# A change to a kernel

A Trainium2 kernel in raw Bass. Each change is traced through the code before it is run; then its result is given, and at the end why.

## The inputs

From the reference program:

~~~python
kernel_name = 'mk_seq_postln_d4_jaxref_r8_5e3ff8'
~~~

The reference program's inputs, by name, type and shape:

~~~text
L0_attn_hidden_states: float32 [1, 1024, 512]
L0_attn_up_w: float32 [128, 512]
L0_attn_gate_w: float32 [128, 512]
L0_attn_local_point: float32 [128]
L0_attn_local_approx_output: float32 [512, 128]
L0_attn_fuse_weight: float32 [512, 128, 6]
L0_attn_discount_factor: float32 [6]
L0_attn_ffn_gate_w: float32 [1248, 512]
L0_attn_ffn_up_w: float32 [1248, 512]
L0_attn_ffn_down_w: float32 [512, 1248]
L0_ffn_W_org: float32 [512, 512]
L0_ffn_lora_down: float32 [8, 512, 64]
L0_ffn_lora_up: float32 [8, 64, 512]
L0_ffn_lora_keys: float32 [8, 128]
L0_ffn_Wq: float32 [128, 512]
L1_attn_weight_qkv: float32 [6144, 512]
L1_attn_weight_proj: float32 [512, 4096]
L1_ffn_gate_w: int32 [512, 1792]
L1_ffn_gate_z: int32 [4, 1792]
L1_ffn_gate_s: float32 [4, 1792]
L1_ffn_up_w: int32 [512, 1792]
L1_ffn_up_z: int32 [4, 1792]
L1_ffn_up_s: float32 [4, 1792]
L1_ffn_down_w: int32 [1792, 512]
L1_ffn_down_z: int32 [14, 512]
L1_ffn_down_s: float32 [14, 512]
L2_attn_Win: float32 [64, 512]
L2_attn_bin: float32 [64]
L2_attn_ln1_w: float32 [4, 64]
L2_attn_ln1_b: float32 [4, 64]
L2_attn_phz_re: float32 [4, 64]
L2_attn_phz_im: float32 [4, 64]
L2_attn_lc_re: float32 [4, 64]
L2_attn_lc_im: float32 [4, 64]
L2_attn_sc_lin: float32 [4, 64]
L2_attn_ln2_w: float32 [4, 64]
L2_attn_ln2_b: float32 [4, 64]
L2_attn_W1: float32 [4, 256, 64]
L2_attn_b1: float32 [4, 256]
L2_attn_W2: float32 [4, 64, 256]
L2_attn_b2: float32 [4, 64]
L2_attn_lnl_w: float32 [64]
L2_attn_lnl_b: float32 [64]
L2_attn_Wout: float32 [512, 64]
L2_attn_bout: float32 [512]
L2_ffn_W_base: float32 [512, 512]
L2_ffn_b_base: float32 [512]
L2_ffn_A: float32 [64, 512]
L2_ffn_B: float32 [512, 64]
L2_ffn_WL: float32 [64, 512]
L2_ffn_WR: float32 [512, 64]
L3_attn_wq_w: float32 [512, 512]
L3_attn_wq_b: float32 [512]
L3_attn_wk_w: float32 [16, 512]
L3_attn_wk_b: float32 [16]
L3_attn_wv_w: float32 [16, 512]
L3_attn_wv_b: float32 [16]
L3_attn_wo_w: float32 [512, 512]
L3_attn_wo_b: float32 [512]
L3_ffn_w_gate: int32 [1376, 512]
L3_ffn_w_up: int32 [1376, 512]
L3_ffn_w_down: int32 [512, 1376]
L3_ffn_scale_gate: float32 []
L3_ffn_scale_up: float32 []
L3_ffn_scale_down: float32 []
~~~

## The kernel

This version passes the check below. Parts that the changes do not touch are left out, as marked.

~~~python
from contextlib import ExitStack
import numpy as np
import concourse.bass as bass
from concourse import mybir
F32 = mybir.dt.float32
F32R = mybir.dt.float32r
BF16 = mybir.dt.bfloat16
I32 = mybir.dt.int32
ALU = mybir.AluOpType
ACT = mybir.ActivationFunctionType
AX = mybir.AxisListType
P = 128
TOK = 1024
DIM = 512
NT = TOK // P
KC = DIM // P
HALF = 512
# ... lines 18 to 20 left out
class Chip:
    def __init__(self, nc, ctx):
        self.nc, self.ctx = nc, ctx
        self.x_tok = self.sb("x_tok", [P, NT, DIM], F32)
        self.x_feat = self.sb("x_feat", [P, KC, TOK], F32)
# ... lines 26 to 30 left out
        self.tail_sems = [self.sem(n) for n in Tail.NAMES]
# ... lines 32 to 34 left out
        self.ffn_base["loaded"] = [0, 0]
        self.tails = self.ln_count = 0
        psum = ctx.enter_context(nc.psum_tensor("psum", [P, 8, 512], F32))
        self.bank = [psum[:, i, :] for i in range(8)]
    def sb(self, name, shape, dt, ctx=None):
        return (ctx or self.ctx).enter_context(self.nc.sbuf_tensor(name, shape, dt))
    def sem(self, name):
        return self.ctx.enter_context(self.nc.semaphore(name))
class Tail:
    NAMES = ("out_ready", "out_taken", "ln_step", "var_ready", "std_ready", "normed", "transposed", "feat_ready")
    def __init__(self, chip, out_bank, tr_bank, last=False):
        self.c, self.out_bank, self.tr_bank, self.last = chip, out_bank, tr_bank, last
        (self.out_ready, self.out_taken, self.ln_step, self.var_ready, self.std_ready, self.normed,
         self.transposed, self.feat_ready) = chip.tail_sems
        self.base = NT * chip.tails
        chip.tails += 1
    def dve(self, dve, t, bias=None):
        c, nc = self.c, self.c.nc
        row = c.x_tok[:, t, :]
        def step(ins):
            c.ln_count += 1
            ins.then_inc(self.ln_step, 1)
            dve.wait_ge(self.ln_step, c.ln_count)
        dve.wait_ge(self.out_ready, self.base + t + 1)
        if bias is None:
            nc.vector.tensor_tensor(row, row, self.out_bank[t % 2][:, :], ALU.add).then_inc(self.out_taken, 1)
            dve.wait_ge(self.out_taken, self.base + t + 1)
        else:
            nc.vector.tensor_tensor(row, row, self.out_bank[t % 2][:, :], ALU.add).then_inc(self.out_taken, 1)
            dve.wait_ge(self.out_taken, self.base + t + 1)
            step(nc.vector.tensor_tensor(row, row, bias[:, :], ALU.add))
        step(nc.vector.bn_stats(c.stats[:, t, :], row))
        nc.vector.bn_aggr(c.mean_var[:, t, :], c.stats[:, t, :]).then_inc(self.var_ready, 1)
        dve.wait_ge(self.std_ready, self.base + t + 1)
        step(nc.vector.reciprocal(c.rstd[:, t:t + 1], c.std[:, t:t + 1]))
        nc.vector.tensor_scalar(row, row, c.mean_var[:, t, 0:1], c.rstd[:, t:t + 1],
                                ALU.subtract, ALU.mult).then_inc(self.normed, 1)
# ... lines 72 to 76 left out
    def act_copy(self, act, t):
# ... lines 78 to 80 left out
        nc.scalar.copy(c.x_feat[:, :, t * P:(t + 1) * P], src).then_inc(self.feat_ready, 1)
    def act(self, act):
        for t in range(NT):
            self.act_std(act, t)
            if t and not self.last:
                self.act_copy(act, t - 1)
        if not self.last:
            self.act_copy(act, NT - 1)
            act.wait_ge(self.feat_ready, self.base + NT)
    def pe(self, pe, t):
        c, nc = self.c, self.c.nc
# ... lines 92 to 98 stand in the diff
                                      c.x_tok[:, t, k * P:(k + 1) * P], c.ident[:, :])
        ins.then_inc(self.transposed, 1)
def each_tile(eng, tiles, body):
    body(0, 0, True)
    body(1, 1, True)
    if tiles >= 4:
        with eng.Fori(1, tiles // 2) as i:
            body(2 * i, 0, False)
# ... lines 107 to 122 stand in the diff
            nc.gpsimd.memset(c.ident[:, :], 0.0).then_inc(zeroed, 1)
            pool.wait_ge(zeroed, 1)
            nc.gpsimd.affine_select(out=c.ident[:, :], in_=c.ident[:, :], compare_op=ALU.not_equal, fill=1.0,
                                    base=0, pattern=[[-1, P]], channel_multiplier=1).then_inc(ready, 1)
# ... lines 127 to 133 stand in the diff
    width = up_width + (DIM if quantised else 0)
    per = -(-tiles // 2)
    groups = (range(0, per), range(per, tiles))
    with ExitStack() as own:
        def sb(n, shape, dt, scope=own):
            return c.sb(f"{name}_{n}", shape, dt, scope)
        def sem(n):
            return c.sem(f"{name}_{n}")
        w_down = sb("w_down", [P, tiles, DIM], F32)
        hidden = sb("hidden", [P, tiles, TOK], F32)
        with ExitStack() as up_stage:
# ... lines 145 to 148 left out
            if zeros is not None:
                z_int = sb("z_int", [P, width], I32, up_stage)
                s_all = sb("s_all", [P, width], F32, up_stage)
            if scale is not None:
                sc = sb("sc", [P, 3], F32, up_stage)
            gate = sb("gate", [P, HALF], F32, up_stage)
        wd = sb("wd", [P, 2, tiles, DIM], F32R)
        part_h = sb("part_h", [P, 2, 2, per, P], F32R)
        g_bank, u_bank = c.bank[0:2], c.bank[2:4]
        tail = Tail(c, c.bank[4:6], c.bank[6:8], last is not None)
        base = c.ffn_base
        (x_hi, x_lo, w_hi, w_lo, gate_done, up_done, gated, product, wd_hi, wd_lo, h_hi, h_lo, h_used,
         dequantised) = c.ffn_sems
        loaded = c.ffn_loaded
        if not quantised:
            down_loaded = sem("down_loaded")
        if zeros is not None:
            zs_loaded, centred = sem("zs_loaded"), sem("centred")
        if scale is not None:
            scale_loaded = sem("scale_loaded")
        if last is not None:
            stored = sem("stored")
        def split_h(engine, t, g, part):
            src = hidden[:, groups[g].start:groups[g].stop, t * P:(t + 1) * P]
            n, u = len(groups[g]), 2 * t + g
            if part == 0:
                if t and g == 0:
                    engine.wait_ge(h_used, base["h_used"] + t)
                elif t:
# ... lines 178 to 187 left out
                else:
                    engine.wait_ge(wd_hi, base["wd_hi"] + f + 1)
                    nc.vector.tensor_tensor(wd[:, 1, f, :], w_down[:, f, :], wd[:, 0, f, :].bitcast(F32),
                                            ALU.subtract).then_inc(wd_lo, 1)
# ... lines 192 to 197 stand in the diff
                def load(f, slot, first):
                    if not first:
                        sp.wait_ge(w_lo, base["w_lo"] + f - 1)
                    sp.dma_start(w_int[:, slot, :], weights[f]).then_inc(loaded[slot], 16)
                    if zeros is not None:
                        if not (first and slot == 0):
                            sp.wait_ge(dequantised, base["dequantised"] + f)
                        sp.dma_start(z_int[:, :], zeros[f].partition_broadcast(P)).then_inc(zs_loaded, 16)
                        sp.dma_start(s_all[:, :], scales[f].partition_broadcast(P)).then_inc(zs_loaded, 16)
                    if first and slot == 1 and extra_loads is not None:
                        extra_loads(sp)
                    if first and slot == 1 and not quantised:
                        sp.dma_start(w_down[:, :, :], down).then_inc(down_loaded, 16)
                each_tile(sp, tiles, load)
                if last is not None:
                    for t in range(NT):
                        sp.wait_ge(tail.normed, tail.base + t + 1)
                        sp.dma_start(last[t], c.x_tok[:, t, :]).then_inc(stored, 16)
                    sp.wait_ge(stored, 16 * NT)
            @block.tensor
            def _(pe):
                if extra_pe is not None:
                    extra_pe[0](pe)
                def gate_and_up(f, slot, first):
                    pe.wait_ge(w_lo, base["w_lo"] + f + 1)
                    for half in range(2):
# ... lines 224 to 227 left out
                        for which, bank, done in ((0, g_bank, gate_done), (1, u_bank, up_done)):
                            for k in range(KC):
                                at = (which * KC + k) * P
                                for n, (w_part, x_part) in enumerate(PASSES):
                                    ins = nc.tensor.matmul(bank[half][:, :], w_up[:, slot, w_part, at:at + P],
                                                           x[:, x_part, k, half * HALF:(half + 1) * HALF],
# ... lines 234 to 236 left out
                for t in range(NT):
                    if t >= 2:
                        pe.wait_ge(tail.out_taken, tail.base + t - 1)
                    if extra_pe is not None:
                        extra_pe[1](pe, t, tail.out_bank[t % 2])
                    for g in range(2):
                        pe.wait_ge(h_lo, base["h_lo"] + 2 * t + g + 1)
                        for f in groups[g]:
                            if t == 0:
                                pe.wait_ge(wd_lo, base["wd_lo"] + f + 1)
                            for n, (h_part, w_part) in enumerate(PASSES):
                                ins = nc.tensor.matmul(tail.out_bank[t % 2][:, :],
                                                       part_h[:, g, h_part, f - groups[g].start, :],
                                                       wd[:, w_part, f, :],
                                                       start=f == 0 and n == 0 and extra_pe is None,
                                                       stop=f == tiles - 1 and n == 2)
                        ins.then_inc(h_used if g == 0 else tail.out_ready, 1)
                        if g == 0 and t:
                            tail.pe(pe, t - 1)
                tail.pe(pe, NT - 1)
            @block.scalar
# ... lines 258 to 263 stand in the diff
                        act.wait_ge(dequantised, base["dequantised"] + f + 1)
                    else:
                        act.wait_ge(loaded[slot], base["loaded"][slot] + 8 * (f - slot) + 16)
                    if not first:
# ... lines 268 to 280 left out
                if extra_act is not None:
                    extra_act(act)
# ... lines 283 to 300 left out
                if not tail.last:
                    tail.act_copy(act, NT - 1)
                    act.wait_ge(tail.feat_ready, tail.base + NT)
            @block.vector
            def _(dve):
                if scale is not None:
                    dve.wait_ge(scale_loaded, 16 * len(scale))
                def split_w_up(f, slot, first):
                    if zeros is not None:
                        dve.wait_ge(loaded[slot], base["loaded"][slot] + 8 * (f - slot) + 16)
# ... lines 311 to 318 left out
                    elif quantised:
                        dve.wait_ge(loaded[slot], base["loaded"][slot] + 8 * (f - slot) + 16)
                        for i in range(2):
                            at = slice(i * KC * P, (i + 1) * KC * P)
# ... lines 323 to 329 left out
                def multiply(f):
                    for half in range(2):
                        dve.wait_ge(gated, base["gated"] + 2 * f + half + 1)
                        dve.wait_ge(up_done, base["up_done"] + 2 * f + half + 1)
                        nc.vector.tensor_tensor(hidden[:, f, half * HALF:(half + 1) * HALF], gate[:, :],
# ... lines 335 to 339 left out
                for half in range(2):
                    dve.wait_ge(x_hi, base["x_hi"] + half + 1)
                    cols = slice(half * HALF, (half + 1) * HALF)
                    nc.vector.tensor_tensor(x[:, 1, :, cols], c.x_feat[:, :, cols], x[:, 0, :, cols].bitcast(F32),
                                            ALU.subtract).then_inc(x_lo, 1)
                split_w_up(1, 1, True)
                if extra_dve is not None:
                    extra_dve(dve)
# ... lines 348 to 365 left out
    for slot in range(2):
        base["loaded"][slot] += 16 * len(range(slot, tiles, 2))
def gradient_ffn(c, a):
    nc = c.nc
    G, GRAD_ORDER_MIN, THD = 6, 4, 2.5
    tiles = a["L0_w"].shape[0]
    with ExitStack() as own:
        def sb(n, shape):
            return c.sb(f"series_{n}", shape, F32, own)
        with ExitStack() as before_terms:
            w_proj = c.sb("series_w_proj", [P, 2, KC, P], F32, before_terms)
        terms = sb("terms", [P, G + 1, TOK])
        w_fuse = sb("w_fuse", [P, G + 1, DIM])
        delta, keep = sb("delta", [P, TOK]), sb("keep", [P, TOK])
        point, disc = sb("point", [P, 1]), sb("disc", [P, G])
        diff, ratio = sb("diff", [P, G]), sb("ratio", [P, G])
# ... lines 382 to 397 stand in the diff
                                               start=k == 0, stop=k == KC - 1)
            ins.then_inc(projected, 1)
        def series(pe, t, bank):
            if t == 0:
                pe.wait_ge(fuse_loaded, 16)
                pe.wait_ge(step, G + 5)
            for m in range(G + 1):
                nc.tensor.matmul(bank[:, :], terms[:, m, t * P:(t + 1) * P], w_fuse[:, m, :],
# ... lines 406 to 409 left out
        def make_terms(dve):
            count = 0
            def then(ins):
                nonlocal count
                count += 1
                ins.then_inc(step, 1)
                dve.wait_ge(step, count)
# ... lines 417 to 420 left out
            for half in range(2):
                cols = slice(half * HALF, (half + 1) * HALF)
                nc.vector.tensor_copy(terms[:, 0, cols], c.bank[4 + half][:, :])
                then(nc.vector.tensor_scalar(delta[:, cols], c.bank[6 + half][:, :], point[:, 0:1], None,
                                             ALU.subtract))
            then(nc.vector.tensor_scalar(keep[:, :], delta[:, :], THD, None, ALU.is_le))
            then(nc.vector.scalar_tensor_tensor(keep[:, :], delta[:, :], -THD, keep[:, :], ALU.is_ge, ALU.mult))
            dve.wait_ge(ratio_ready, 1)
            for m in range(1, G + 1):
                then(nc.vector.scalar_tensor_tensor(terms[:, m, :], terms[:, m - 1, :], ratio[:, m - 1:m],
# ... lines 431 to 450 stand in the diff
        def sem(n):
            return c.sem(f"lora_{n}")
        w_org, w_eff = sb("w_org", [P, KC, DIM]), sb("w_eff", [P, KC, DIM])
        down, up, up_c = sb("down", [P, RC, DIM]), sb("up", [P, RC, DIM]), sb("up_c", [P, RC, DIM])
        wq, keys = sb("wq", [P, KC, K]), sb("keys", [P, E])
        mean, q, q_wide = sb("mean", [P, KC]), sb("q", [P, 1]), sb("q_wide", [P, P])
# ... lines 457 to 463 stand in the diff
        delta_ready, eff_ready, step = sem("delta"), sem("eff"), sem("step")
        with nc.Block() as block:
            @block.sync
            def _(sp):
                sp.dma_start(wq[:, :, :], a["L0_wq"]).then_inc(q_loaded, 16)
                sp.dma_start(keys[:, :], a["L0_keys"]).then_inc(q_loaded, 16)
# ... lines 470 to 478 stand in the diff
                pe.wait_ge(mean_ready, 1)
                for k in range(KC):
                    ins = nc.tensor.matmul(c.bank[0][:, 0:1], wq[:, k, :], mean[:, k:k + 1],
                                           start=k == 0, stop=k == KC - 1)
                ins.then_inc(q_ready, 1)
                pe.wait_ge(wide_ready, 1)
                nc.tensor.matmul(c.bank[1][:, 0:E], q_wide[:, :], keys[:, :], start=True, stop=True)\
                    .then_inc(scores_ready, 1)
                pe.wait_ge(w_loaded, 48)
                pe.wait_ge(coeff_ready, 1)
                for i in range(KC):
                    for r in range(RC):
                        ins = nc.tensor.matmul(c.bank[i][:, :], down[:, r, i * P:(i + 1) * P], up_c[:, r, :],
                                               start=r == 0, stop=r == RC - 1)
                    ins.then_inc(delta_ready, 1)
                pe.wait_ge(eff_ready, KC)
                for t in range(NT):
# ... lines 496 to 508 stand in the diff
                def then(ins):
                    nonlocal count
                    count += 1
                    ins.then_inc(step, 1)
                    dve.wait_ge(step, count)
                then(nc.vector.tensor_reduce(mean[:, :], c.x_feat[:, :, :], AX.X, ALU.add))
                nc.vector.tensor_scalar(mean[:, :], mean[:, :], 1.0 / TOK, None, ALU.mult).then_inc(mean_ready, 1)
                dve.wait_ge(q_ready, 1)
                then(nc.vector.tensor_copy(q[:, :], c.bank[0][:, 0:1]))
# ... lines 518 to 520 left out
                then(nc.vector.tensor_reduce(top[:, :], c.bank[1][:, 0:E], AX.X, ALU.max))
                nc.vector.tensor_scalar(neg[:, :], top[:, :], -(K ** -0.5), None, ALU.mult).then_inc(top_ready, 1)
                dve.wait_ge(e_ready, 1)
                then(nc.vector.tensor_reduce(total[:, :], e[:, :], AX.X, ALU.add))
# ... lines 525 to 527 left out
                for r in range(RC):
                    for h in range(P // R):
                        rows, expert = slice(h * R, (h + 1) * R), r * (P // R) + h
                        ins = nc.vector.tensor_scalar(up_c[rows, r, :], up[rows, r, :],
                                                      coeff[rows, expert:expert + 1], None, ALU.mult)
                ins.then_inc(coeff_ready, 1)
                for i in range(KC):
                    dve.wait_ge(delta_ready, i + 1)
                    nc.vector.tensor_tensor(w_eff[:, i, :], w_org[:, i, :], c.bank[i][:, :], ALU.add)\
# ... lines 537 to 600 stand in the diff
    with ExitStack() as own:
        def sb(n, shape):
            return c.sb(f"two_{n}", shape, F32, own)
        def sem(n):
            return c.sem(f"two_{n}")
        base, w_eff, bias = sb("base", [P, KC, DIM]), sb("w_eff", [P, KC, DIM]), sb("bias", [P, DIM])
        low, high = sb("low", [R, 2, DIM]), sb("high", [R, 2, DIM])
        low_sum, high_sum = sb("low_sum", [R, DIM]), sb("high_sum", [R, DIM])
        tail = Tail(c, c.bank[4:6], c.bank[6:8])
        loaded, summed, delta_ready, eff_ready = sem("loaded"), sem("summed"), sem("delta"), sem("eff")
        base_loaded = sem("base_loaded")
        with nc.Block() as block:
            @block.sync
            def _(sp):
                sp.dma_start(low[:, :, :], a["L2_low"]).then_inc(loaded, 16)
                sp.dma_start(high[:, :, :], a["L2_high"]).then_inc(loaded, 16)
                sp.dma_start(base[:, :, :], a["L2_base"]).then_inc(base_loaded, 16)
                sp.dma_start(bias[:, :], a["L2_bias"].partition_broadcast(P)).then_inc(base_loaded, 16)
            @block.tensor
            def _(pe):
                pe.wait_ge(summed, 2)
                for i in range(KC):
                    nc.tensor.matmul(c.bank[i][:, :], low_sum[:, i * P:(i + 1) * P], high_sum[:, :],
                                     start=True, stop=True).then_inc(delta_ready, 1)
                pe.wait_ge(eff_ready, KC)
                for t in range(NT):
                    product_tiles(c, pe, tail, w_eff, t)
                    if t:
                        tail.pe(pe, t - 1)
                tail.pe(pe, NT - 1)
            @block.scalar
            def _(act):
                tail.act(act)
            @block.vector
            def _(dve):
                dve.wait_ge(loaded, 32)
                for pair, total in ((low, low_sum), (high, high_sum)):
                    nc.vector.tensor_tensor(total[:, :], pair[:, 0, :], pair[:, 1, :], ALU.add).then_inc(summed, 1)
                dve.wait_ge(base_loaded, 32)
                for i in range(KC):
                    dve.wait_ge(delta_ready, i + 1)
                    nc.vector.scalar_tensor_tensor(w_eff[:, i, :], c.bank[i][:, :], SCALING, base[:, i, :],
                                                   ALU.mult, ALU.add).then_inc(eff_ready, 1)
                for t in range(NT):
                    tail.dve(dve, t, bias)
C_DIM, C_DEPTH, C_FF = 64, 4, 256
class Rotation:
    LEVELS = 10
    def __init__(self, c, own):
# ... lines 650 to 654 left out
        self.other = c.sb("rot_other", [P, C_DEPTH, TOK // 2], F32, own)
        self.tmp = c.sb("rot_tmp", [P, C_DEPTH, TOK // 2], F32, own)
        self.par = c.sb("rot_par", [P, 4, C_DEPTH], F32, own)
        self.turn = c.sb("rot_turn", [P, self.LEVELS, 2, C_DEPTH], F32, own)
        self.small = c.sb("rot_small", [P, 8, C_DEPTH], F32, own)
        self.sign = c.sb("rot_sign", [P, 1], F32, own)
        self.loaded, self.step = c.sem("rot_loaded"), c.sem("rot_step")
# ... lines 662 to 664 left out
    def load(self, sp, a):
        sp.dma_start(self.par[:, :, :], a["L2_par"]).then_inc(self.loaded, 16)
    def act(self, act):
        nc, small = self.c.nc, self.small
        act.wait_ge(self.size_ready, 1)
        nc.scalar.activation(small[:, 5, :], small[:, 4, :], ACT.Sqrt).then_inc(self.root_ready, 1)
        act.wait_ge(self.size_ready, 2)
        nc.scalar.activation(self.decay[:, :], small[:, 6, :], ACT.Tanh).then_inc(self.decay_ready, 1)
    def dve(self, dve):
# ... lines 674 to 682 left out
        dve.wait_ge(self.loaded, 16)
# ... lines 684 to 687 left out
        then(tt(length, big, zero, ALU.add))
# ... lines 689 to 694 left out
        tt(size, size, root, ALU.add).then_inc(self.size_ready, 1)
# ... lines 696 to 715 left out
    def pool(self, pool):
        nc, wave, other, tmp = self.c.nc, self.wave, self.other, self.tmp
        count = 0
        def then(ins):
            nonlocal count
            count += 1
            ins.then_inc(self.step, 1)
            pool.wait_ge(self.step, count)
        mul = nc.gpsimd.tensor_tensor
        for half, (re, im, sign) in enumerate(((1.0, 0.0, 1.0), (0.0, 1.0, -1.0))):
# ... lines 726 to 741 left out
        pool.wait_ge(self.loaded, 16)
# ... lines 743 to 747 left out
def conv_stack(c, a):
    nc, rot = c.nc, c.rot
    FT = C_FF // P
    LOW = C_DIM
    with ExitStack() as own:
        def sb(n, shape):
            return c.sb(f"conv_{n}", shape, F32, own)
        def sem(n):
            return c.sem(f"conv_{n}")
# ... lines 757 to 759 left out
        cols, col, last_cols = sb("cols", [P, C_DEPTH, 4 + FT]), sb("col", [P, 4 + FT]), sb("last_cols", [LOW, 2])
# ... lines 761 to 770 left out
        tail = Tail(c, c.bank[4:6], c.bank[6:8])
        tr_bank, half_bank, ff_bank = c.bank[0:2], (c.bank[2], c.bank[7]), c.bank[3:7]
        HT = NT // 2
        loaded, const = sem("loaded"), sem("const")
        step, h_in = sem("step"), sem("h_in")
# ... lines 776 to 781 left out
        with nc.Block() as block:
            @block.sync
            def _(sp):
                for dst, src in ((w_in, "C_in"), (w_out, "C_out"), (w1_all, "C_w1"), (w2, "C_w2"), (cols, "C_cols"),
                                 (last_cols, "C_last")):
                    sp.dma_start(dst[:], a[src]).then_inc(loaded, 16)
                for i, src in enumerate(("C_b2", "C_sc")):
                    part = rows[:, i * C_DEPTH:(i + 1) * C_DEPTH, :]
                    sp.dma_start(part, a[src].partition_broadcast(P)).then_inc(loaded, 16)
                sp.dma_start(rows[:, 2 * C_DEPTH, :], a["C_bin"].partition_broadcast(P)).then_inc(loaded, 16)
                sp.dma_start(out_bias[:, :], a["C_bout"].partition_broadcast(P)).then_inc(loaded, 16)
            @block.gpsimd
            def _(pool):
# ... lines 795 to 803 left out
                pool.wait_ge(loaded, LOADS)
# ... lines 805 to 813 left out
                def prepare(i, first):
# ... lines 815 to 819 left out
                    nc.gpsimd.tensor_copy(col[:, :], cols[:, i, :]).then_inc(col_ready, 1)
# ... lines 821 to 827 left out
            def _(pe):
                pe.wait_ge(loaded, LOADS)
# ... lines 830 to 882 left out
            def _(act):
                act.wait_ge(loaded, LOADS)
# ... lines 885 to 906 left out
            def _(dve):
                state_of = {"count": 0, "base": 0}
                def then(ins):
                    state_of["count"] += 1
                    ins.then_inc(step, 1)
                    dve.wait_ge(step, state_of["base"] + state_of["count"])
# ... lines 913 to 919 left out
                def norm(n, copies):
                    for half in range(2):
# ... lines 922 to 927 left out
                        ts(var[:, at], total[:, at], 1.0 / LOW, EPS, ALU.mult, ALU.add).then_inc(var_ready, 1)
# ... lines 929 to 934 left out
                dve.wait_ge(loaded, LOADS)
                dve.wait_ge(rot.half_ready, 1)
                dve.wait_ge(rot.decay_ready, 1)
# ... lines 938 to 942 left out
                with dve.Fori(0, C_DEPTH) as i:
                    state_of["count"], state_of["base"] = PRE, STEPS * i
                    norm(2 * i, 2)
                    for half in range(2):
# ... lines 947 to 953 left out
                        tt(back[:, part], state[:, part], rot.wave[:, i, part], ALU.mult).then_inc(back_ready, 1)
# ... lines 955 to 973 left out
def attention_plan():
# ... lines 975 to 983 left out
    plan, pending, step, value_lag = [], [], 0, 5
# ... lines 985 to 1036 left out
def causal_attention(c, a):
# ... lines 1038 to 1043 left out
    with ExitStack() as own:
        def sb(n, shape, dt=F32, scope=own):
            return c.sb(f"mqa_{n}", shape, dt, scope)
        def sem(n):
            return c.sem(f"mqa_{n}")
        wq, wo = sb("wq", [P, KC, DIM]), sb("wo", [P, KC, DIM])
# ... lines 1050 to 1065 left out
        w_loaded, wo_loaded, const = sem("w_loaded"), sem("wo_loaded"), sem("const")
# ... lines 1067 to 1070 left out
        max_ready, max_taken, step = sem("max_ready"), sem("max_taken"), sem("step")
# ... lines 1072 to 1078 left out
        def cols(t):
            return slice(t * P, (t + 1) * P)
        with nc.Block() as block:
            @block.sync
            def _(sp):
                for dst, src in ((wq, "A_wq"), (wk, "A_wk"), (bq, "A_bq"), (bk, "A_bk")):
                    sp.dma_start(dst[:], a[src]).then_inc(w_loaded, 16)
                sp.dma_start(wo[:, :, :], a["A_wo"]).then_inc(wo_loaded, 16)
                sp.dma_start(bo[:, :], a["A_bo"].partition_broadcast(P)).then_inc(wo_loaded, 16)
                for m in range(KC):
                    sp.wait_ge(q_split, 2 * m + 2)
                    for j in range(4):
                        src = slice(32 * j, 32 * j + 32)
                        for slot, part in enumerate((q_hi, q_hi, q_lo)):
                            sp.dma_start(stack[32 * slot:32 * slot + 32, 4 * m + j, :].bitcast(F32),
                                         part[src, m % 2, :].bitcast(F32))\
                                .then_inc(stacked[m], 16)
                for event in plan:
                    if event[0] == "shift_rows":
                        i = event[1]
                        sp.wait_ge(turn_taken, turn_use[event] + 1)
                        sp.dma_start(stack[SPLIT:SHIFTED, :, cols(order[i])].bitcast(F32), rows[:, i % 2, :].bitcast(F32))\
                            .then_inc(rows_sent[i % 2], 16)
            @block.gpsimd
            def _(pool):
                nc.gpsimd.memset(ident_b[:, :], 0.0)
                nc.gpsimd.memset(hide_k[:, :], 0.0)
                nc.gpsimd.memset(hide_q[:, :, :], 0.0).then_inc(const, 1)
                pool.wait_ge(const, 1)
                nc.gpsimd.affine_select(out=ident_b[:, :], in_=ident_b[:, :], compare_op=ALU.not_equal, fill=1.0,
                                        base=0, pattern=[[-1, P]], channel_multiplier=1)
                nc.gpsimd.affine_select(out=hide_k[:, :], in_=hide_k[:, :], compare_op=ALU.is_ge, fill=HIDE,
                                        base=0, pattern=[[-1, P]], channel_multiplier=1)
                nc.gpsimd.affine_select(out=hide_q[:, :, :], in_=hide_q[:, :, :], compare_op=ALU.is_ge, fill=HIDE,
                                        base=0, pattern=[[0, 4], [1, P]], channel_multiplier=-1).then_inc(const, 1)
            @block.tensor
            def _(pe):
# ... lines 1116 to 1141 left out
                for event in plan:
# ... lines 1143 to 1202 left out
                    elif kind == "project":
                        if i == 0:
                            pe.wait_ge(wo_loaded, 32)
# ... lines 1206 to 1216 left out
            def _(act):
                act.wait_ge(w_loaded, 64)
                for head in range(2):
                    for half in range(2):
                        part, bank = slice(half * HALF, (half + 1) * HALF), c.bank[4 + 2 * head + half]
# ... lines 1222 to 1234 left out
                for event in plan:
# ... lines 1236 to 1266 left out
                    elif kind == "feat":
                        act.wait_ge(feat_turned, i + 1)
                        nc.scalar.copy(c.x_feat[:, :, cols(qt)], turn_bank.rearrange("p (k n) -> p k n", k=KC))\
                            .then_inc(turn_taken, 1)
            @block.vector
            def _(dve):
                count = 0
                def then(ins):
                    nonlocal count
                    count += 1
                    ins.then_inc(step, 1)
                    dve.wait_ge(step, count)
                tt, ts, stt = nc.vector.tensor_tensor, nc.vector.tensor_scalar, nc.vector.scalar_tensor_tensor
                last = slice(SPLIT, SHIFTED)
# ... lines 1281 to 1284 left out
                mid = slice(32, 64)
                for head in range(2):
                    for half in range(2):
                        part, bank = slice(half * HALF, (half + 1) * HALF), c.bank[4 + 2 * head + half]
                        dve.wait_ge(k_rounded, 2 * head + half + 1)
                        stt(keys[mid, head, part], bank[mid, :], bk[mid, head:head + 1],
                            keys[mid, head, part].bitcast(F32), ALU.add, ALU.subtract).then_inc(k_split, 1)
                for n in range(2 * KC):
                    m, half = divmod(n, 2)
                    part = slice(half * HALF, (half + 1) * HALF)
                    dve.wait_ge(q_rounded, n + 1)
                    stt(q_lo[:, m % 2, part], c.bank[n % 4], bq[:, m:m + 1],
                        q_hi[:, m % 2, part].bitcast(F32), ALU.add, ALU.subtract).then_inc(q_split, 1)
                dve.wait_ge(v_turned, 1)
                nc.vector.tensor_copy(v[:, :, :], c.bank[4][:, 0:NT * 2 * HD].rearrange("p (t d) -> p t d", t=NT))\
# ... lines 1300 to 1302 left out
                for event in plan:
                    kind, i = event[0], event[1]
                    qt = order[i]
                    row = c.x_tok[:, qt, :]
                    segments = -(-(qt + 1) * P // HALF)
                    if kind == "max":
                        _, _, n, heads, lo, width = event
                        dve.wait_ge(max_ready, n + 1)
                        nc.vector.tensor_reduce(top[:, i % 2, lo // HALF, heads[0]:heads[-1] + 1],
# ... lines 1312 to 1314 left out
                    elif kind == "shift":
# ... lines 1316 to 1328 left out
                    elif kind == "heads":
# ... lines 1330 to 1342 left out
                    elif kind == "project":
                        dve.wait_ge(out_ready, i + 1)
                        if i == 0:
                            dve.wait_ge(wo_loaded, 32)
                        tt(row, row, turn_bank, ALU.add).then_inc(turn_taken, 1)
                        dve.wait_ge(turn_taken, turn_use[event] + 1)
                        then(tt(row, row, bo[:, :], ALU.add))
                        then(nc.vector.bn_stats(c.stats[:, qt, :], row))
                        nc.vector.bn_aggr(c.mean_var[:, qt, :], c.stats[:, qt, :]).then_inc(var_ready, 1)
                    elif kind == "norm":
                        dve.wait_ge(std_ready, i + 1)
# ... lines 1354 to 1389 stand in the diff
            conv_stack(c, a)
        if "L2_ffn" in LAYERS:
            two_loras(c, a)
        if "L3_attn" in LAYERS:
            causal_attention(c, a)
        swiglu(c, "L3_ffn", a["L3_w"].shape[0], a["L3_w"],
               scale=[a["L3_scale_gate"], a["L3_scale_up"], a["L3_scale_down"]], last=out_rows)
def up_tiles(w, tiles):
    w = np.asarray(w)
    w = np.pad(w, ((0, 0), (0, tiles * P - w.shape[1])))
    return w.reshape(KC, P, tiles, P).transpose(2, 1, 0, 3).reshape(tiles, P, KC * P)
def down_tiles(w, tiles):
    w = np.asarray(w)
    return np.pad(w, ((0, tiles * P - w.shape[0]), (0, 0))).reshape(tiles, P, w.shape[1])
def chunks(w):
    return w.reshape(-1, P, w.shape[1]).transpose(1, 0, 2)
def layout(v):
    v = {k: np.asarray(x) for k, x in v.items()}
    x = np.asarray(v["L0_attn_hidden_states"])[0]
    a = {"x_tok": x, "x_feat": x.T}
    a["L1_w"] = np.concatenate([up_tiles(v["L1_ffn_gate_w"], 14), up_tiles(v["L1_ffn_up_w"], 14),
                                down_tiles(v["L1_ffn_down_w"], 14)], 2)
    for n, k in (("z", "z"), ("s", "s")):
        g, u, d = (np.asarray(v[f"L1_ffn_{w}_{k}"]) for w in ("gate", "up", "down"))
        cols = lambda m: m.reshape(KC, 14, P).transpose(1, 0, 2).reshape(14, KC * P)
        a["L1_" + n] = np.concatenate([cols(g), cols(u), d], 1)
# ... lines 1416 to 1419 left out
    a["L0_w"] = np.concatenate([up_tiles(v["L0_attn_ffn_gate_w"].T, 10), up_tiles(v["L0_attn_ffn_up_w"].T, 10)], 2)
    a["L0_down"] = down_tiles(v["L0_attn_ffn_down_w"].T, 10).transpose(1, 0, 2)
    a["L0_proj"] = np.stack([chunks(v["L0_attn_up_w"].T), chunks(v["L0_attn_gate_w"].T)], 1)
# ... lines 1423 to 1427 left out
    a["L0_lora_down"] = chunks(v["L0_ffn_lora_down"].transpose(0, 2, 1).reshape(DIM, DIM))
    a["L0_up"] = chunks(v["L0_ffn_lora_up"].reshape(DIM, DIM))
    a["L0_wq"] = chunks(v["L0_ffn_Wq"].T)
    a["L0_keys"] = v["L0_ffn_lora_keys"].T
    qkv = v["L1_attn_weight_qkv"].reshape(8, 6, P, DIM)
    a["L1_wv"] = qkv[:, 5].transpose(1, 0, 2)
    a["L1_wo"] = v["L1_attn_weight_proj"].reshape(DIM, 8, 4, P).transpose(1, 3, 2, 0)
    k_w, k_b = v["L3_attn_wk_w"].T, v["L3_attn_wk_b"]
    wk, bk = np.zeros((DIM, 2, P), k_w.dtype), np.zeros((P, 2), k_b.dtype)
# ... lines 1437 to 1459 left out
def kernel(**inputs):
# ... lines 1461 to 1464 left out
    args = {k[3:]: nc.dram_tensor(k, v.shape, mybir.dt.from_np(v.dtype), kind="ExternalInput").ap()
            for k, v in arrays.items()}
    out = nc.dram_tensor("out_0_dram", (TOK, DIM), F32, kind="ExternalOutput").ap()
    build(nc, args, out)
    r = run_bass_kernel_spmd(nc, [arrays], core_ids=[0])
    return r.results[0]["out_0_dram"].reshape(1, TOK, DIM)
~~~

## The check

Each version is built for the chip and then run in the instruction-level simulator with its race detector on. The run must end, and the outputs must be finite and agree with the reference within bounds. A version can fail by a data race, a semaphore race, a deadlock, NaN or inf, wrong values, a read of memory that it has not written, or a refusal by the build. The simulator fills memory that was never written with NaN and refuses most reads of bytes that still belong to an earlier tile. The race detector takes semaphore waits and drains, with what follows from them, as order. Queue order serves between TensorE's matmuls and transposes, except in the row-tile case below; on another engine it does not order a compute instruction's write after an earlier compute instruction's read, whatever the distance. It also counts as data races, when nothing orders them, two engines on one PSUM bank and 32-partition quadrant, reads included; two matmuls from different row tiles of one tiling mode into one bank and quadrant; and two Pool instructions in which different Q7 cores both read or both write the same 16 partitions, the cores being counted from each operand's start partition. A wait on an engine's compute instruction covers its earlier compute instructions. Most reads of SBUF or PSUM bytes last written under another tensor's name are refused, padding included.

## Change 1, to the kernel above

~~~diff
--- before.py
+++ after.py
@@ -92,7 +92,7 @@
         if self.last:
             return
         pe.wait_ge(self.normed, self.base + t + 1)
-        if t >= 2:
+        if t + self.base >= 2:
             pe.wait_ge(self.feat_ready, self.base + t - 1)
         for k in range(KC):
             ins = nc.tensor.transpose(self.tr_bank[t % 2][:, k * P:(k + 1) * P],
@@ -107,16 +107,11 @@
             body(2 * i + 1, 1, False)
     if tiles % 2:
         body(tiles - 1, 0, False)
-def setup(c, x_tok_dram, x_feat_dram):
+def setup(c):
     nc = c.nc
     c.eps = c.sb("eps", [P, 1], F32)
-    loaded, ready, zeroed = c.sem("x_loaded"), c.sem("const_ready"), c.sem("ident_zeroed")
+    ready, zeroed = c.sem("const_ready"), c.sem("ident_zeroed")
     with nc.Block() as block:
-        @block.sync
-        def _(sp):
-            sp.dma_start(c.x_feat[:, :, :], x_feat_dram.rearrange("(k p) n -> p k n", p=P)).then_inc(loaded, 16)
-            sp.dma_start(c.x_tok[:, :, :], x_tok_dram.rearrange("(t p) n -> p t n", p=P)).then_inc(loaded, 16)
-            sp.wait_ge(loaded, 32)
         @block.gpsimd
         def _(pool):
             nc.gpsimd.memset(c.eps[:, :], EPS)
@@ -127,7 +122,7 @@
             pool.wait_ge(ready, 1)
 PASSES = ((0, 0), (0, 1), (1, 0))
 def swiglu(c, name, tiles, weights, zeros=None, scales=None, scale=None, down=None, last=None,
-           extra_loads=None, extra_dve=None, extra_pe=None, extra_act=None):
+           x_loaded=None, first_loads=None, extra_loads=None, extra_dve=None, extra_pe=None, extra_act=None):
     nc = c.nc
     quantised = down is None
     up_width = 2 * KC * P
@@ -192,6 +187,8 @@
         with nc.Block() as block:
             @block.sync
             def _(sp):
+                if first_loads is not None:
+                    first_loads(sp)
                 if scale is not None:
                     for i, s in enumerate(scale):
                         sp.dma_start(sc[:, i:i + 1], s.partition_broadcast(P)).then_inc(scale_loaded, 16)
@@ -258,6 +255,8 @@
             def _(act):
                 for half in range(2):
                     cols = slice(half * HALF, (half + 1) * HALF)
+                    if x_loaded is not None:
+                        act.wait_ge(x_loaded[half], 16)
                     nc.scalar.copy(x[:, 0, :, cols], c.x_feat[:, :, cols]).then_inc(x_hi, 1)
                 def split_w_up(f, slot, first):
                     if quantised:
@@ -382,16 +381,24 @@
         proj_loaded, small_loaded = c.sem("series_proj_loaded"), c.sem("series_small_loaded")
         fuse_loaded, projected = c.sem("series_fuse_loaded"), c.sem("series_projected")
         diff_ready, ratio_ready = c.sem("series_diff_ready"), c.sem("series_ratio_ready")
-        step = c.sem("series_step")
+        step, tok_loaded = c.sem("series_step"), c.sem("x_tok_loaded")
+        x_loaded = [c.sem(f"x_loaded{half}") for half in range(2)]
+        def stream(sp):
+            sp.dma_start(w_proj[:, :, :, :], a["L0_proj"]).then_inc(proj_loaded, 16)
+            for half in range(2):
+                cols = slice(half * HALF, (half + 1) * HALF)
+                sp.dma_start(c.x_feat[:, :, cols], a["x_feat"].rearrange("(k p) n -> p k n", p=P)[:, :, cols])\
+                    .then_inc(x_loaded[half], 16)
         def loads(sp):
-            sp.dma_start(w_proj[:, :, :, :], a["L0_proj"]).then_inc(proj_loaded, 16)
             sp.dma_start(point[:, :], a["L0_point"]).then_inc(small_loaded, 16)
             sp.dma_start(disc[:, :], a["L0_disc"].partition_broadcast(P)).then_inc(small_loaded, 16)
             sp.dma_start(w_fuse[:, :, :], a["L0_fuse"]).then_inc(fuse_loaded, 16)
+            sp.dma_start(c.x_tok[:, :, :], a["x_tok"].rearrange("(t p) n -> p t n", p=P)).then_inc(tok_loaded, 16)
         def project(pe):
             pe.wait_ge(proj_loaded, 16)
-            for which in range(2):
-                for half in range(2):
+            for half in range(2):
+                pe.wait_ge(x_loaded[half], 16)
+                for which in range(2):
                     for k in range(KC):
                         ins = nc.tensor.matmul(c.bank[4 + 2 * which + half][:, :], w_proj[:, which, k, :],
                                                c.x_feat[:, k, half * HALF:(half + 1) * HALF],
@@ -431,20 +438,23 @@
                                                     delta[:, :], ALU.mult, ALU.mult))
                 if m == GRAD_ORDER_MIN + 1:
                     then(nc.vector.tensor_tensor(terms[:, m, :], terms[:, m, :], keep[:, :], ALU.mult))
-        swiglu(c, "L0_attn", tiles, a["L0_w"], down=a["L0_down"], extra_loads=loads, extra_dve=make_terms,
+            dve.wait_ge(tok_loaded, 16)
+        swiglu(c, "L0_attn", tiles, a["L0_w"], down=a["L0_down"], x_loaded=x_loaded, first_loads=stream,
+               extra_loads=loads, extra_dve=make_terms,
                extra_pe=(project, series), extra_act=ratios)
 def product_tiles(c, pe, tail, w, t, chunks=KC):
     nc = c.nc
-    if t >= 2:
+    if t + tail.base >= 2:
         pe.wait_ge(tail.out_taken, tail.base + t - 1)
     for k in range(chunks):
         ins = nc.tensor.matmul(tail.out_bank[t % 2][:, :], c.x_feat[:, k, t * P:(t + 1) * P], w[:, k, :],
                                start=k == 0, stop=k == chunks - 1)
     ins.then_inc(tail.out_ready, 1)
-def merged_lora(c, a):
+def lora_then_single_key(c, a):
     nc = c.nc
     E, R, K = 8, 64, P
     RC = E * R // P
+    KV, PER, SLOTS = 8, 4, 4
     with ExitStack() as own:
         def sb(n, shape):
             return c.sb(f"lora_{n}", shape, F32, own)
@@ -457,7 +467,12 @@
         top, neg, e, total, inv, coeff = (sb("top", [P, 1]), sb("neg", [P, 1]), sb("e", [P, E]),
                                           sb("total", [P, 1]), sb("inv", [P, 1]), sb("coeff", [P, E]))
         ones = sb("ones", [P, P])
+        wv, wo = sb("wv", [P, KV, DIM]), sb("wo", [P, SLOTS, PER, DIM])
+        pair, wo_sum, w_values = sb("pair", [P, 2, DIM]), sb("wo_sum", [P, KV, DIM]), sb("w_values", [P, KC, DIM])
         tail = Tail(c, c.bank[4:6], c.bank[6:8])
+        tail_values = Tail(c, c.bank[4:6], c.bank[6:8])
+        wv_loaded, wo_loaded = sem("wv_loaded"), [sem(f"wo_loaded{g}") for g in range(SLOTS)]
+        paired, summed, merged, values_ready = sem("paired"), sem("summed"), sem("merged"), sem("values_ready")
         w_loaded, q_loaded = sem("w_loaded"), sem("q_loaded")
         ones_ready, mean_ready, q_ready, wide_ready = sem("ones"), sem("mean"), sem("q"), sem("wide")
         scores_ready, top_ready, e_ready, coeff_ready = sem("scores"), sem("top"), sem("e"), sem("coeff")
@@ -470,9 +485,16 @@
                 sp.dma_start(up[:, :, :], a["L0_up"]).then_inc(w_loaded, 16)
                 sp.dma_start(down[:, :, :], a["L0_lora_down"]).then_inc(w_loaded, 16)
                 sp.dma_start(w_org[:, :, :], a["L0_org"]).then_inc(w_loaded, 16)
+                c.rot.load(sp, a)
+                sp.dma_start(wv[:, :, :], a["L1_wv"]).then_inc(wv_loaded, 16)
+                for g in range(KV):
+                    if g >= SLOTS:
+                        sp.wait_ge(paired, g - SLOTS + 1)
+                    sp.dma_start(wo[:, g % SLOTS, :, :], a["L1_wo"][g]).then_inc(wo_loaded[g % SLOTS], 16)
             @block.gpsimd
             def _(pool):
                 nc.gpsimd.memset(ones[:, :], 1.0).then_inc(ones_ready, 1)
+                c.rot.pool(pool)
             @block.tensor
             def _(pe):
                 pe.wait_ge(q_loaded, 32)
@@ -496,13 +518,32 @@
                     product_tiles(c, pe, tail, w_eff, t)
                     if t:
                         tail.pe(pe, t - 1)
-                tail.pe(pe, NT - 1)
+                pe.wait_ge(wv_loaded, 16)
+                for g in range(KV):
+                    pe.wait_ge(summed, g + 1)
+                    for i in range(KC):
+                        ins = nc.tensor.matmul(c.bank[i][:, :], wv[:, g, i * P:(i + 1) * P], wo_sum[:, g, :],
+                                               start=g == 0, stop=g == KV - 1)
+                        if g == KV - 1:
+                            ins.then_inc(merged, 1)
+                    if g == 1:
+                        tail.pe(pe, NT - 1)
+                pe.wait_ge(tail.feat_ready, tail.base + NT)
+                for t in range(NT):
+                    if t == 0:
+                        pe.wait_ge(values_ready, KC)
+                    product_tiles(c, pe, tail_values, w_values, t)
+                    if t:
+                        tail_values.pe(pe, t - 1)
+                tail_values.pe(pe, NT - 1)
             @block.scalar
             def _(act):
                 act.wait_ge(top_ready, 1)
                 nc.scalar.activation(e[:, :], c.bank[1][:, 0:E], ACT.Exp, bias=neg[:, 0:1], scale=K ** -0.5)\
                     .then_inc(e_ready, 1)
                 tail.act(act)
+                c.rot.act(act)
+                tail_values.act(act)
             @block.vector
             def _(dve):
                 count = 0
@@ -537,64 +578,20 @@
                         .then_inc(eff_ready, 1)
                 for t in range(NT):
                     tail.dve(dve, t)
-def single_key_attention(c, a):
-    nc = c.nc
-    KV, PER = 8, 4
-    with ExitStack() as own:
-        def sb(n, shape):
-            return c.sb(f"single_{n}", shape, F32, own)
-        def sem(n):
-            return c.sem(f"single_{n}")
-        wv, wo = sb("wv", [P, KV, DIM]), sb("wo", [P, KV, PER, DIM])
-        pair, wo_sum, w_eff = sb("pair", [P, 2, DIM]), sb("wo_sum", [P, KV, DIM]), sb("w_eff", [P, KC, DIM])
-        tail = Tail(c, c.bank[4:6], c.bank[6:8])
-        wv_loaded, wo_loaded = sem("wv_loaded"), [sem(f"wo_loaded{g}") for g in range(KV)]
-        paired, summed, merged, eff_ready = sem("paired"), sem("summed"), sem("merged"), sem("eff_ready")
-        with nc.Block() as block:
-            @block.sync
-            def _(sp):
-                c.rot.load(sp, a)
-                sp.dma_start(wv[:, :, :], a["L1_wv"]).then_inc(wv_loaded, 16)
-                for g in range(KV):
-                    sp.dma_start(wo[:, g, :, :], a["L1_wo"][g]).then_inc(wo_loaded[g], 16)
-            block.gpsimd(c.rot.pool)
-            @block.tensor
-            def _(pe):
-                pe.wait_ge(wv_loaded, 16)
-                for g in range(KV):
-                    pe.wait_ge(summed, g + 1)
-                    for i in range(KC):
-                        ins = nc.tensor.matmul(c.bank[i][:, :], wv[:, g, i * P:(i + 1) * P], wo_sum[:, g, :],
-                                               start=g == 0, stop=g == KV - 1)
-                ins.then_inc(merged, 1)
-                pe.wait_ge(eff_ready, 1)
+                    dve.wait_ge(wo_loaded[t % SLOTS], 16 * (t // SLOTS + 1))
+                    if t:
+                        dve.wait_ge(summed, t)
+                    nc.vector.tensor_tensor(pair[:, :, :], wo[:, t % SLOTS, 0:2, :], wo[:, t % SLOTS, 2:4, :],
+                                            ALU.add).then_inc(paired, 1)
+                    dve.wait_ge(paired, t + 1)
+                    nc.vector.tensor_tensor(wo_sum[:, t, :], pair[:, 0, :], pair[:, 1, :], ALU.add)\
+                        .then_inc(summed, 1)
+                c.rot.dve(dve)
+                for i in range(KC):
+                    dve.wait_ge(merged, i + 1)
+                    nc.vector.tensor_copy(w_values[:, i, :], c.bank[i][:, :]).then_inc(values_ready, 1)
                 for t in range(NT):
-                    product_tiles(c, pe, tail, w_eff, t)
-                    if t:
-                        tail.pe(pe, t - 1)
-                tail.pe(pe, NT - 1)
-            @block.scalar
-            def _(act):
-                c.rot.act(act)
-                tail.act(act)
-            @block.vector
-            def _(dve):
-                c.rot.dve(dve)
-                for g in range(KV):
-                    dve.wait_ge(wo_loaded[g], 16)
-                    if g:
-                        dve.wait_ge(summed, g)
-                    nc.vector.tensor_tensor(pair[:, :, :], wo[:, g, 0:2, :], wo[:, g, 2:4, :], ALU.add)\
-                        .then_inc(paired, 1)
-                    dve.wait_ge(paired, g + 1)
-                    nc.vector.tensor_tensor(wo_sum[:, g, :], pair[:, 0, :], pair[:, 1, :], ALU.add)\
-                        .then_inc(summed, 1)
-                dve.wait_ge(merged, 1)
-                for i in range(KC):
-                    ins = nc.vector.tensor_copy(w_eff[:, i, :], c.bank[i][:, :])
-                ins.then_inc(eff_ready, 1)
-                for t in range(NT):
-                    tail.dve(dve, t)
+                    tail_values.dve(dve, t)
 def two_loras(c, a):
     nc = c.nc
     R, SCALING = 64, 16 / 64
@@ -1354,36 +1351,16 @@
                         then(nc.vector.reciprocal(c.rstd[:, qt:qt + 1], c.std[:, qt:qt + 1]))
                         ts(row, row, c.mean_var[:, qt, 0:1], c.rstd[:, qt:qt + 1], ALU.subtract, ALU.mult)\
                             .then_inc(normed, 1)
-def only_rotation(c, a):
-    with c.nc.Block() as block:
-        @block.sync
-        def _(sp):
-            c.rot.load(sp, a)
-        @block.vector
-        def _(dve):
-            c.rot.dve(dve)
-        @block.scalar
-        def _(act):
-            c.rot.act(act)
-        @block.gpsimd
-        def _(pool):
-            c.rot.pool(pool)
 LAYERS = ["L0_attn", "L0_ffn", "L1_attn", "L1_ffn", "L2_attn", "L2_ffn", "L3_attn", "L3_ffn"]
 def build(nc, a, out):
     with ExitStack() as ctx:
         c = Chip(nc, ctx)
-        setup(c, a["x_tok"], a["x_feat"])
-        if "L0_attn" in LAYERS:
-            gradient_ffn(c, a)
+        setup(c)
+        gradient_ffn(c, a)
         out_rows = out.rearrange("(t p) n -> t p n", p=P)
-        if "L0_ffn" in LAYERS:
-            merged_lora(c, a)
         with ExitStack() as scope:
             c.rot = Rotation(c, scope)
-            if "L1_attn" in LAYERS:
-                single_key_attention(c, a)
-            elif "L2_attn" in LAYERS:
-                only_rotation(c, a)
+            lora_then_single_key(c, a)
         if "L1_ffn" in LAYERS:
             swiglu(c, "L1_ffn", a["L1_w"].shape[0], a["L1_w"], zeros=a["L1_z"], scales=a["L1_s"])
         if "L2_attn" in LAYERS:
~~~

### Trace

1. The hunks in order.
   - `Tail.pe`: the guard becomes `t + self.base >= 2`, on `feat_ready` and the transpose banks.
   - `setup`: the x DMAs, their semaphore and their wait go.
   - `swiglu` signature: gains `x_loaded` and `first_loads`. Its sync block calls `first_loads`, and ACT waits `x_loaded[half]`.
   - `gradient_ffn`: new `stream`, with `w_proj` and two halves of `x_feat`. `x_tok` joins `loads`, `project` runs halves outermost, and `make_terms` ends with a wait on `tok_loaded`.
   - `product_tiles`: the guard becomes `t + tail.base >= 2`.
   - `lora_then_single_key`: the LoRA and single-key blocks merge, with a four-slot `wo`, a second tail, a per-bank `merged`, and the rotation work.
   - `build`: calls unconditionally, with Rotation allocated earlier.

2. Who fills `x_feat` before its first read? `stream` writes columns 0..511 with `x_loaded[0]` and 512..1023 with `x_loaded[1]`, one DMA per semaphore. ACT copies a half after `act.wait_ge(x_loaded[half], 16)`. DVE reads the same half after `x_hi`, which that ACT copy increments. PE reads a half after `pe.wait_ge(x_loaded[half], 16)`. All three readers are ordered.

3. Who fills `x_tok`? The DMA sits in `loads`, called at `first and slot == 1`, where `load` has neither a `w_lo` wait nor a zeros wait. SP therefore reaches it unconditionally. DVE runs `dve.wait_ge(tok_loaded, 16)` in `extra_dve`, before the tail's `row` add. PE transposes a row only after `normed`, which is behind that wait. Closed.

4. Does the `project` reordering break accumulation? Each (which, half) pair still runs its four k in sequence into its own bank `4 + 2 * which + half`, with start at k=0. One `projected` increment follows on the last matmul. The Trainium skill's TensorE page says MATMULs complete in program order, so it covers all four banks. `w_proj` shares bytes with the later `terms`; `terms` in make_terms is written from banks that the projection fills. The exact wait on `projected` is in left-out lines 417 to 420, which the diff does not touch.

5. Bases of the shared tail semaphores: L0_attn has 0, `tail` 8, `tail_values` 16, L1_ffn 24. The constructors run in that order, and the last L0_attn counts are 8. `tail` t=0 asks `out_taken >= 7`, already met. `tail_values` t=0 asks 15, i.e. `tail` t=6 (8+6+1), the last user of bank 4. At t=1 it asks 16, t=7, bank 5. At t=2 it asks 17. In `pe`, `tail_values` t=0 asks `feat_ready >= 15`, the copy of tile 6 out of bank 6. Could a later tail hang because an earlier one left a count short? `tail.dve` waits absolute `out_taken` values and `act` waits `feat_ready` at base + NT, so those tails already need full counts. Closed.

6. Slots of `wo`. SP loads g=0..3 at once. For g=4 it waits `paired >= 1`, for g=7 `paired >= 4`. DVE at t=0 waits `wo_loaded[0] >= 16`; at t=4 it waits 16*(4//4+1)=32; at t=7, `wo_loaded[3] >= 32`. `paired` t+1 comes from the instruction that read slot t, so the overwrite is ordered. The second DMA on a semaphore is issued only after the wait for 16 was passed and `paired` signalled, so the increments cannot mix.

7. `pair` on DVE: at t the rewrite waits `summed >= t`, so the earlier `wo_sum` read has finished. The read of `pair` waits `paired >= t + 1`. `wo_sum[:, t, :]` has its own slice. The wait before the read of `pair` is needed, as the skill's VectorE page says the DRAIN does not make a same-engine read-after-write safe. Both waits are present.

8. Is there a wait cycle? PE issues products 0..7 and transposes 0..6. At g=0 it waits `summed >= 1`, at g=1 `summed >= 2`; both come from DVE t=0 and t=1. `tail.pe(7)` then needs `normed` 16, which DVE reaches from products and ACT std alone, and `feat_ready >= 14`, i.e. tile 5. ACT copies tile 5 after std of tile 6; its transpose is issued already. While PE sits at g=0, DVE needs only products PE has already issued, as all eight come before the g loop. Each product t>=2 needs `out_taken` of t-2, and DVE's t-2 step then waits for `wo_loaded`. For t=4 that DMA needs `paired >= 1`, long done. No cycle.

9. Rotation placement. ACT finishes `tail.act`, which needs PE's transpose 7 at g=1, then enters `rot.act` and waits `size_ready`. DVE enters `rot.dve` after its eighth sum. Neither transpose 7 nor sums 0..7 need the rotation, so ACT reaches `rot.act`. The pool rotation is issued behind the `ones` memset, and the SP load of `par` that it waits for precedes the gated `wo` loads. The left-out parts of `rot.dve` and `rot.pool` are unchanged and shared a block with the same four engines.

10. PSUM banks 0..3. The delta sums there are read by DVE before `eff_ready` KC, for which PE waits before its products, so g=0's start is safe. The g accumulation is interleaved only with transposes to bank 7 (t=7), another bank, so no zero region is shared. At g=7 each bank i increments `merged`; DVE copies bank i at `merged >= i + 1` while PE writes bank i+1 or above. No shared bank. PE reads `w_values` after `values_ready` 4.

11. Is `x_feat` complete for the second layer? PE waits `feat_ready >= tail.base + NT` = 16 before `product_tiles(c, pe, tail_values, ...)`. ACT overwrites tile t in the second tail after `transposed` 16+t+1, behind product t on PE. In the first tail the same holds.

12. Second use of `x_tok`, `mean_var`, `rstd` and `std` at tile t. The first tail's last DVE instruction reads `mean_var` and writes `row`, incrementing `normed` without a DVE wait. A rewrite without order would race on DVE. The second tail first waits `out_ready >= 17 + t`; that product follows all of PE's `normed` waits, up to 16 in `tail.pe(7)`. PE's transposes of `x_tok` precede it too. `std` is rewritten by ACT after `var_ready` 17+t, behind the DVE reciprocal. Ordered.

13. Space: the LoRA matrices take 40 KiB plus about 4 KiB of small ones, and the new buffers 16+32+4+16+8 = 76 KiB, so about 120 KiB. The former single-key set was 108 KiB beside the same Rotation. L1_ffn holds `w_down` 28, `hidden` 56, `wd` 56 and `part_h` 14 KiB together, 154 KiB. The new peak is lower. Semaphores: +2 in loading, 13 to 9 in the merge, a net decrease.

14. Operands: the new `wo`, `pair` and `w_values` are full 128-partition F32 tiles. The DMA source `a["L1_wo"][g]` is [P, 4, DIM], matching `wo[:, g % SLOTS, :, :]`. Nothing puts PSUM on Pool or DMA.

15. The riskiest new access is the second tail's rewriting of per-tile state within one block; `dve.wait_ge(self.out_ready, self.base + t + 1)` with PE's `normed` waits closes it. No fault emerged from the printed lines, so the forecast is a pass, with the unprinted rotation lines the main residue.

Verdict before the run: it passes the check (chance of passing: 88 in 100).

### Result

The version passed the check.

## Why change 1 passed

A near version failed with a semaphore race:

~~~text
SemaphoreRace: Activation (I-734) waits for semaphore $133 x_loaded >= 16, which can be met by SP (I-75) (incremented it to 16) and also by SP (I-76) (incremented it to 32): on hardware the wait may pass after either.
~~~

From that version to this one:

~~~diff
--- before.py
+++ after.py
@@ -257,5 +257,5 @@
                     cols = slice(half * HALF, (half + 1) * HALF)
                     if x_loaded is not None:
-                        act.wait_ge(x_loaded, 16 * (half + 1))
+                        act.wait_ge(x_loaded[half], 16)
                     nc.scalar.copy(x[:, 0, :, cols], c.x_feat[:, :, cols]).then_inc(x_hi, 1)
                 def split_w_up(f, slot, first):
@@ -382,5 +382,6 @@
         fuse_loaded, projected = c.sem("series_fuse_loaded"), c.sem("series_projected")
         diff_ready, ratio_ready = c.sem("series_diff_ready"), c.sem("series_ratio_ready")
-        step, x_loaded, tok_loaded = c.sem("series_step"), c.sem("x_loaded"), c.sem("x_tok_loaded")
+        step, tok_loaded = c.sem("series_step"), c.sem("x_tok_loaded")
+        x_loaded = [c.sem(f"x_loaded{half}") for half in range(2)]
         def stream(sp):
             sp.dma_start(w_proj[:, :, :, :], a["L0_proj"]).then_inc(proj_loaded, 16)
@@ -388,5 +389,5 @@
                 cols = slice(half * HALF, (half + 1) * HALF)
                 sp.dma_start(c.x_feat[:, :, cols], a["x_feat"].rearrange("(k p) n -> p k n", p=P)[:, :, cols])\
-                    .then_inc(x_loaded, 16)
+                    .then_inc(x_loaded[half], 16)
         def loads(sp):
             sp.dma_start(point[:, :], a["L0_point"]).then_inc(small_loaded, 16)
@@ -397,5 +398,5 @@
             pe.wait_ge(proj_loaded, 16)
             for half in range(2):
-                pe.wait_ge(x_loaded, 16 * (half + 1))
+                pe.wait_ge(x_loaded[half], 16)
                 for which in range(2):
                     for k in range(KC):
~~~

The easiest place to break was the new two-part load of `x_feat`, which is read half by half while both DMAs may be in flight. `stream` gives each half its own semaphore, `.then_inc(x_loaded[half], 16)`, and ACT and PE wait `wait_ge(x_loaded[half], 16)`. Only one DMA increments each semaphore, so 16 means that this half has landed. DVE reads a half after `x_hi`, behind ACT's copy.

The near version used one `x_loaded` for both DMAs and waited for `16 * (half + 1)`. Its message says that ACT's wait for 16 can be met by SP I-75 and also by SP I-76. It adds that on hardware the wait may pass after either. The Trainium skill's DMA page gives the reason: a DMA's 16 increments come from engines that finish independently, so two in-flight DMAs on one semaphore can reach 16 before the first has landed.

Elsewhere, the second DMA on a `wo_loaded` semaphore is gated by `sp.wait_ge(paired, g - SLOTS + 1)`, and `t + tail.base >= 2` keeps the second tail's first products behind the earlier tail's bank reads.

The trace in hindsight. The forecast was right. Step 2 decided the point that the near version failed: "one DMA per semaphore". Steps 5 to 12 close the merge.

Step 8 has one false word: "`normed` 16, which DVE reaches from products and ACT std alone". Before its eighth tile DVE also passes the `wo_loaded` waits of tiles 0 to 6, and those for tiles 4 to 6 depend on SP's waits for `paired` 1 to 3. The step itself later names `wo_loaded`; no cycle arises.

Steps 4, 9, 11 and 12 rest partly on left-out lines: the `projected` wait, the rotation, `act_copy` and `act_std`. The pass settles those doubts for the check; on a chip they are not run.

To carry over. When one DMA is split so that consumers can start on the first part, check that each part in flight has its own semaphore, or that the later DMA's increments are ordered after the earlier one's wait or after all of the earlier one's increments.
